# A change to a kernel

A Trainium2 kernel in raw Bass. Each change is traced through the code before it is run; then its result is given, and at the end why.

## The inputs

From the reference program:

~~~python
kernel_name = 'mk_xattn_ffn_d2_seqx_r8_c9b1b0'
~~~

The reference program's inputs, by name, type and shape:

~~~text
x: float32 [4, 512, 128]
ctx_768: float32 [4, 77, 96]
L0_xattn_Wq: float32 [128, 128]
L0_xattn_bq: float32 [128]
L0_xattn_Wk: float32 [96, 128]
L0_xattn_bk: float32 [128]
L0_xattn_Wv: float32 [96, 128]
L0_xattn_bv: float32 [128]
L0_xattn_Wo: float32 [128, 128]
L0_xattn_bo: float32 [128]
L0_ffn_Ws1: float32 [128, 64]
L0_ffn_Ws2: float32 [64, 128]
L0_ffn_W1: float32 [8, 128, 64]
L0_ffn_W2: float32 [8, 64, 128]
L0_ffn_Wr: float32 [128, 8]
L1_xattn_Wq: float32 [128, 128]
L1_xattn_bq: float32 [128]
L1_xattn_Wk: float32 [96, 128]
L1_xattn_bk: float32 [128]
L1_xattn_Wv: float32 [96, 128]
L1_xattn_bv: float32 [128]
L1_ffn_Ws: float32 [128, 8]
L1_ffn_bs: float32 [8]
L1_ffn_W1: float32 [8, 128, 512]
L1_ffn_b1: float32 [8, 512]
L1_ffn_W2: float32 [8, 512, 128]
L1_ffn_b2: float32 [8, 128]
~~~

## The kernel

This version passes the check below. Parts that the changes do not touch are left out, as marked.

~~~python
from contextlib import ExitStack
import numpy as np
import concourse.bass as bass
from concourse import mybir
F32 = mybir.dt.float32
BF16 = mybir.dt.bfloat16
F16 = mybir.dt.float16
I32 = mybir.dt.int32
U16 = mybir.dt.uint16
ALU = mybir.AluOpType
ACT = mybir.ActivationFunctionType
X = mybir.AxisListType.X
P = 128
B, T, D = 4, 512, 128
J = T // P
# ... lines 16 to 23 left out
GC = -(-GK // P)
CW = -(-GK // GC)
CH = G * GC
PAIRS = J * G // 2
WINDOW = max(c * CW % NK for c in range(GC)) + CW
GD = GH * HD
E, F = 8, 512
# ... lines 31 to 43 left out
NG = len(GROUPS)
# ... lines 45 to 47 left out
INDEX_GROUPS = ((0, 1), (1, 4), (4, 8))
# ... lines 49 to 56 left out
               1: {0: (0, 1), 1: (2,), 5: (3,), 7: (4,), 8: (5,), 9: (6,), 10: (7,)},
               2: {0: (0, 1), 1: (2,), 5: (3,), 6: (4,), 7: (5,), 9: (6,), 10: (7,)}}
MAXIMA_SLOTS = {0: PIECE_SLOTS[0], 1: PIECE_SLOTS[1], 2: {0: (0, 1), 2: (2,), 5: (3,), 6: (4,), 7: (5,), 9: (6,), 10: (7,)}}
TURN_SLOTS = {0: {9: (0, 1), 11: (2,)}, 1: {10: (0, 1), 11: (2,)}, 2: {8: (0, 1), 10: (2,)}}
# ... lines 61 to 68 stand in the diff
    r = np.arange(P)
    ident = np.eye(P, dtype=np.float32)
    head_mask = (r[:, None] // HD == np.arange(H)[None]).astype(np.float32)
    part_mask = (r[:, None] % GD // HD == np.arange(GH)[None]).astype(np.float32)
    rows = np.arange(GC)[None, :, None] * CW + r[:, None, None]
    own_head = (rows // NK == np.arange(GD)[None, None] // HD) & (r[:, None, None] < CW) & (rows < GK)
    value_mask = own_head.astype(np.float32).reshape(P, GC * GD)
    slot = np.stack([r + P * s for s in range(SH)], 1).astype(np.float32)
    c32 = np.concatenate([ident, head_mask, value_mask, slot], 1)
    prefix = (r[:, None] <= r[None]).astype(np.float32)
    same = r[:, None] // NT == r[None] // NT
    before = (same & (r[:, None] % NT < r[None] % NT)).astype(np.float32)
    ones = np.ones((P, P), np.float32)
    same = same.astype(np.float32)
    slots = np.broadcast_to(np.arange(CAP, dtype=np.float32), (P, CAP))
    neg = -1.0 * (np.arange(HK)[None] // NK == np.arange(H)[:, None]).astype(np.float32)
    c16 = np.ascontiguousarray(np.concatenate([ident, prefix, before, ones, same, slots], 1).view(np.uint16)[:, 1::2])
# ... lines 86 to 92 left out
    cbits = np.broadcast_to(bits.reshape(1, -1), (P, bits.size))
# ... lines 94 to 98 left out
def program(nc, a, out):
    NSTEP = BITS // FAST
    K = 1 << FAST
    with ExitStack() as ctx:
        def sb(name, shape, dt=F32):
            return ctx.enter_context(nc.sbuf_tensor(name, shape, dt))
        def sem(name):
            return ctx.enter_context(nc.semaphore(name))
# ... lines 107 to 111 left out
        ident = c32[:, 0:P]
# ... lines 113 to 121 left out
        ident16, prefix, before, ones16, same16 = (c16[:, i * P:(i + 1) * P] for i in range(5))
# ... lines 123 to 155 left out
        pT = sb("pT", [P, 2, CH, T])
# ... lines 157 to 183 left out
        lg = sb("lg", [P, 2, J, E])
        lm = sb("lm", [P, 2, J])
        prob = sb("prob", [P, E, NT])
        probT = sb("probT", [P, P])
# ... lines 188 to 193 stand in the diff
        enough = sb("enough", [P, 1], BF16)
        cand = sb("cand", [P, K])
        follow = sb("follow", [P, K, K])
        ge = sb("ge", [P, 2, E, NT], BF16)
# ... lines 198 to 213 left out
        xin = pT[:, 0, 0:5, :].rearrange("p a t -> p (a t)")[:, 0:E * SH * ROW].rearrange("p (e s n) -> p e s n", e=E, s=SH)
# ... lines 215 to 219 left out
        hg = pT[:, 1, 0:4, :].rearrange("p a t -> p (a t)").rearrange("p (u c n) -> p u c n", u=2, c=FC)
        y = pT[:, 1, 4:8, :].rearrange("p a t -> p (a t)").rearrange("p (e s n) -> p e s n", e=E, s=SH)
        ST_ps = bank[2:4]
        flag_ps = bank[6][0:1, 511:512]
        tail2_ps, tail1_ps, prep_ps = bank[4], bank[5:7], bank[7]
# ... lines 225 to 229 left out
        spread_ps = [bank[7], bank[7], bank[5], bank[4]]
# ... lines 231 to 265 left out
        hid_ps_done, hid_done, hid2_done = (sem(n) for n in ("hid_ps_done", "hid_done", "hid2_done"))
        ffn_ps_done, res2_done = sem("ffn_ps_done"), sem("res2_done")
        s1_ps_done, sub1_done, exp1_done = (sem(n) for n in ("s1_ps_done", "sub1_done", "exp1_done"))
        p1T_ps_done, p1T_done, o1_ps_done, res3_done, r1_done = (sem(n) for n in ("p1T_ps_done", "p1T_done", "o1_ps_done", "res3_done", "r1_done"))
        lg1_ps_done, sub2_done, exp2_done, prob_done = sem("lg1_ps_done"), sem("sub2_done"), sem("exp2_done"), sem("prob_done")
        ge_done, cnt_ps_done = sem("ge_done"), sem("cnt_ps_done")
        rep_done, spread_ps_done, spread_done, mark_done, act_count_done = (
            sem(n) for n in ("rep_done", "spread_ps_done", "spread_done", "mark_done", "act_count_done"))
        probT_ps_done, part_ps_done, chosenT_done = sem("probT_ps_done"), sem("part_ps_done"), sem("chosenT_done")
        chosen_done, chosenT_ps_done, pre_done, base_ps_done, cumx_done, idx_ps_done, idx_done = (
            sem(n) for n in ("chosen_done", "chosenT_ps_done", "pre_done", "base_ps_done", "cumx_done", "idx_ps_done", "idx_done"))
        xinT_ps_done, xinT_done, h_ps_done, gelu_done, y_ps_done, y_done = (
            sem(n) for n in ("xinT_ps_done", "xinT_done", "h_ps_done", "gelu_done", "y_ps_done", "y_done"))
        half_set, own_base_done, onehot_done = sem("half_set"), sem("own_base_done"), sem("onehot_done")
# ... lines 280 to 307 left out
        TILE = PREFIX + (
            ("clip", 6), ("exp", 1), ("weigh", 4), ("weights_T", CH), ("weights_copy", GC), ("attend", CH), ("attended", 4),
            ("att_T", 1), ("att_copy", 1), ("project", 1), ("add_att", 3), ("rstd1", 2), ("norm1", 1), ("turn1", 1), ("turned1", 1),
# ... lines 311 to 313 left out
        TILE += (
            ("stats2", 2), ("rstd2", 2), ("norm2", 1), ("turn2", 1), ("turned2", 1), ("query1", 1), ("queried1", 1), ("score1", 1),
            ("shift1", 3), ("exp1", 1), ("weigh1", 3), ("weights1_T", 1), ("weights1_copy", 1), ("attend1", 1), ("add_att1", 3),
            ("rstd3", 2), ("norm3", 1), ("turn3", 1), ("turned3", 1), ("route1", 1), ("shift2", 3), ("exp2", 1), ("share", 8),
# ... lines 318 to 335 left out
        arena0, arena1 = (pT[:, u].rearrange("p c t -> p (c t)") for u in range(2))
# ... lines 337 to 366 left out
        def prefix_stages(eng, stages, at, i):
            if eng is nc.vector:
                go = Turns(eng, stages, "fetch", at)
                go(); go.end(eng.tensor_copy(spans["x"], x[:, bass.ds(i, 1), :].rearrange("p o d -> p (o d)")))
                go(); go.end(eng.tensor_tensor(kbd, kT[:, bass.ds(i // J, 1), :].broadcast_to([P, H, NK]),
                                               head_mask.unsqueeze(2).broadcast_to([P, H, NK]), ALU.mult))
# ... lines 373 to 379 left out
            if eng is nc.tensor:
                go = Turns(eng, stages, "turn0", at)
                go(); go.end(eng.transpose(bank[0][:, 0:P], spans["n"], ident))
# ... lines 383 to 423 left out
        def run_tile(eng, i):
# ... lines 425 to 428 left out
            if eng is nc.vector:
# ... lines 430 to 435 left out
                go(); go.end(eng.tensor_tensor(heads, heads, spans["m"].unsqueeze(2).broadcast_to([P, H, NK]), ALU.subtract))
# ... lines 437 to 439 left out
                go(); go.end(eng.tensor_tensor(heads, heads, spans["den"].unsqueeze(2).broadcast_to([P, H, NK]), ALU.mult))
# ... lines 441 to 472 left out
                go = stage("weigh1")
# ... lines 474 to 484 left out
                go = stage("share")
# ... lines 486 to 492 left out
                go(); go.end(eng.tensor_tensor(prob[:, :, bass.ds(i, 1)], spans["a"].unsqueeze(2), spans["b"].unsqueeze(2), ALU.add))
# ... lines 494 to 496 left out
            if eng is nc.tensor:
                go = stage("weights_T")
                for c in range(GC):
                    for g in range(G):
                        o = g * GK + c * CW
                        go(); go.end(eng.transpose(bank[5 + c][0:CW, g * P:(g + 1) * P], spans["w"][:, o:o + CW], ident))
# ... lines 503 to 509 left out
                def turned(name, b, src, rows=P):
                    go = stage(name)
                    go(); go.end(eng.transpose(bank[b][0:rows, 0:P], src, ident))
# ... lines 513 to 516 left out
                product("project", bank[0][:, 0:D], spans["nT"], w_q[:, 2, :])
# ... lines 518 to 525 left out
                turned("weights1_T", 1, spans["w"][:, 0:NK], NK)
                product("attend1", bank[0][:, 0:D], spans["wT"][0:NK, 0:P], spans["v1"][0:NK, :])
                turned("turn3", 0, spans["n"])
                product("route1", bank[1][:, 0:E], spans["nT"], w_r[:, 1, :])
            if eng is nc.scalar:
                def one(name, to, src, func=ACT.Copy, **more):
                    go = stage(name)
                    go(); go.end(eng.activation(to, src, func, **more))
# ... lines 534 to 558 left out
        def _(sp):
# ... lines 560 to 570 left out
            sp.dma_start(bo_rows[:], a["L0_xattn_bo"].rearrange("(o d) -> o d", o=1).broadcast_to([P, D])).then_inc(ld_bo, 16)
# ... lines 572 to 576 left out
            sp.dma_start(bs_rows[:], a["L1_ffn_bs"].rearrange("(o d) -> o d", o=1).broadcast_to([P, E])).then_inc(ld_rt, 16)
# ... lines 578 to 593 left out
            sp.dma_start(b2_rows[:], a["L1_ffn_b2"].rearrange("(o e) d -> o e d", o=1).broadcast_to([P, E, D])).then_inc(ld_b2, 16)
# ... lines 595 to 619 left out
        def _(act):
# ... lines 621 to 625 left out
            def copy_T(n, u, ps, j0=0, j1=J):
                cols = slice(j0 * P, j1 * P)
                act.wait_ge(xnT_ps_done[n], u + 1)
                nc.scalar.copy(xnT[:, n, cols], ps[:, cols]).then_inc(xnT_done[n], 1)
# ... lines 630 to 641 left out
            copy_T(0, 0, prep_ps)
# ... lines 643 to 652 left out
            copy_T(0, 1, prep_ps)
# ... lines 654 to 656 left out
            q_high(1)
            def hidden(t, u, j0, j1, ps):
                cols = slice(j0 * P, (j0 + j1) // 2 * P)
                act.wait_ge(hid_ps_done, 2 * (u + 1))
# ... lines 661 to 672 stand in the diff
                nc.scalar.copy(p1T[:, cols], ps[0:NK, cols]).then_inc(p1T_done, 1)
            def share_exp(t, u, j0, j1):
                act.wait_ge(sub2_done, u + 1)
                nc.scalar.activation(lg[:, t % 2, j0:j1], lg[:, t % 2, j0:j1], ACT.Exp).then_inc(exp2_done, 1)
            def spread_out(t):
                act.wait_ge(spread_ps_done, t + 1)
                if t == 0:
                    act.wait_ge(o_ps_done, B - 1)
                nc.scalar.copy(spread[:, t, :], spread_ps[t]).then_inc(spread_done, 1)
            for ph in range(B):
                b = ph
                for s in range(SLOTS):
# ... lines 685 to 690 stand in the diff
                    if b < B - 1:
                        n = chunk_rows(s // G)
                        nc.scalar.activation(pT[0:n, b % 2, s, :], ST_ps[s % 2][0:n, :], ACT.Exp).then_inc(exp_done, 1)
                    else:
                        half, i0 = 2 * s // SLOTS, s * PIECES % CH
                        n = chunk_rows(i0 // G)
                        nc.scalar.activation(pT[0:n, b % 2, i0:i0 + PIECES, half * HT:(half + 1) * HT],
                                             ST_ps[s % 2][0:n, :].rearrange("p (i t) -> p i t", i=PIECES), ACT.Exp).then_inc(exp_done, 1)
                    if b + 2 < B and s == prep_slot(b):
                        copy_T(0, b + 2, prep_ps)
# ... lines 701 to 723 left out
                    t = ph - 1
                    if t >= 0 and s == step_slot(ph, "turn"):
                        copy_T(1, t, tail1_ps[0])
# ... lines 727 to 739 stand in the diff
            (ua, a0, a1, aps, aps1), (ub, b0, b1_, bps, bps1) = units(B - 1)
            t = B - 2
# ... lines 742 to 761 stand in the diff
            act.wait_ge(spread_ps_done, UNITS)
            for i in range(LEVELS):
                act.wait_ge(mark_done, i + 1)
                nc.scalar.activation(marks[:, 1, :].rearrange("p (b t) -> p b t", b=ACT_T), counted_ps, ACT.Sign, bias=mark[:, i % 2:i % 2 + 1],
                                     scale=-1.0, accum_out=found[:, 1:2]).then_inc(act_count_done, 1)
            nc.scalar.activation(idle[:, 0:1], half_neg[:, 0:1], ACT.Gelu_apprx_tanh)
            def experts(again):
                for k, (e, h0, h1) in enumerate(GROUPS):
                    n, rows = again * NG + k, slice(h0 * P, h1 * P)
                    act.wait_ge(xinT_ps_done, n + 1)
                    nc.scalar.copy(xinT[:, k % 2, rows], bank[k % 2][:, rows]).then_inc(xinT_done, 1)
                    if n >= 2:
                        act.wait_ge(y_ps_done, n - 1)
                    for c in range(FC):
                        act.wait_ge(h_ps_done, n * FC + c + 1)
                        nc.scalar.activation(hg[:, k % 2, c, rows], bank[2 + c][:, rows], ACT.Gelu_apprx_tanh,
# ... lines 778 to 803 left out
        def _(pe):
# ... lines 805 to 813 left out
            def warm(n, b):
                for _ in range(n):
                    pe.matmul(bank[b][:, :], ident16, c16[:, 0:4 * P], start=True, stop=True)
# ... lines 817 to 819 left out
            def transposes(n, b, ps, j0=0, j1=J):
                src = xn if n == 0 else res[:, b * J:(b + 1) * J, :]
                for j in range(j0, j1):
                    ins = pe.transpose(ps[:, j * P:(j + 1) * P], src[:, j, :], ident)
# ... lines 824 to 837 left out
            def scores(b, u):
# ... lines 839 to 851 left out
                for k in range(2):
                    rows = slice((g0 + k) * GD, (g0 + k + 1) * GD)
                    pe.matmul(bank[to + k][:, 0:GK], q_hi[rows, b % 2, j * P:(j + 1) * P], k_max[rows, b].rearrange("p h k -> p (h k)"),
# ... lines 855 to 893 left out
            def attend(b, c):
# ... lines 895 to 904 left out
                for to, of in ((den_ps, value_mask), (O_ps, None)):
                    for g in range(G):
                        lhsT = v8[0:n, b, c, g, :] if of is None else of[0:n, c, :]
                        ins = pe.matmul(to[g * GD:(g + 1) * GD, :], lhsT, pT[0:n, b % 2, c * G + g, :], start=(c == 0),
# ... lines 909 to 911 left out
            def attend_half(half, c):
# ... lines 913 to 920 left out
                for to, by in ((den_ps, value_mask), (O_ps, None)):
                    for g in range(G):
                        lhsT = v8[0:n, b, c, g, :] if by is None else by[0:n, c, :]
                        ins = pe.matmul(to[g * GD:(g + 1) * GD, of], lhsT, pT[0:n, b % 2, c * G + g, of], start=(c == 0),
                                        stop=(c == GC - 1), tile_position=(0, g * GD))
                    if c == GC - 1:
                        ins.then_inc(den_ps_done if to is den_ps else o_ps_done, 1)
            def spreads(t, u, j0, j1):
# ... lines 929 to 936 stand in the diff
                if u == 0:
                    pe.wait_ge(ld_q, 48)
                for j in range(j0, j1):
                    ins = pe.matmul(ps[1][:, j * P:(j + 1) * P], attT[:, j * P:(j + 1) * P], w_q[:, 2, :], start=True, stop=True)
                ins.then_inc(wo_ps_done, 1)
            def residual_T(n, t, u, ps, j0=0, j1=J):
                pe.wait_ge((None, res1_done, res2_done, res3_done)[n], u + 1)
                if n == 2 and t == 0:
                    pe.wait_ge(once_done, 6)
                elif n == 2 and t < B - 2:
                    pe.wait_ge(sub2_done, t)
                transposes(n, t, ps, j0, j1)
            def hidden(u, j0, j1, ps):
                pe.wait_ge(xnT_done[1], u + 1)
                jm = (j0 + j1) // 2
                for k, (ja, jb) in enumerate(((j0, jm), (jm, j1))):
                    pe.matmul(ps[1][k * F0:(k + 1) * F0, j0 * P:jm * P], w_c[:, 0:F0], xnT[:, 1, ja * P:jb * P], start=True, stop=True,
                              tile_position=(0, k * F0)).then_inc(hid_ps_done, 1)
            def shared(u, j0, j1, ps):
                pe.wait_ge(hid2_done, u + 1)
                jm = (j0 + j1) // 2
                for j in range(j0, jm):
                    for k in range(2):
                        rows = slice(k * F0, (k + 1) * F0)
                        ins = pe.matmul(ps[1 - k][:, j * P:(j + 1) * P], hid2[rows, j * P:(j + 1) * P], w_s2[rows, :], start=True, stop=True,
                                        tile_position=(k * F0, 0))
                        if j == jm - 1:
                            ins.then_inc(ffn_ps_done, 1)
            def scores1(t, u, j0, j1, ps):
                pe.wait_ge(xnT_done[2], u + 1)
                for j in range(j0, j1):
                    ins = pe.matmul(ps[:, j * NK:(j + 1) * NK], xnT[:, 2, j * P:(j + 1) * P], key_map[:, t, :], start=True, stop=True)
                ins.then_inc(s1_ps_done, 1)
            def weights1_T(u, j0, j1, ps):
                pe.wait_ge(exp1_done, u + 1)
                for j in range(j0, j1):
                    ins = pe.transpose(ps[0:NK, j * P:(j + 1) * P], p1[:, j, :], ident)
                ins.then_inc(p1T_ps_done, 1)
            def attend1(t, u, j0, j1, ps):
# ... lines 976 to 979 left out
            def route1(u, j0, j1, ps):
                pe.wait_ge(xnT_done[3], u + 1)
                for j in range(j0, j1):
                    ins = pe.matmul(logits(ps)[:, j, :], xnT[:, 3, j * P:(j + 1) * P], w_c[:, F0:F0 + E], start=True, stop=True)
                ins.then_inc(lg1_ps_done, 1)
# ... lines 985 to 988 left out
            for b in range(B):
                ins = pe.transpose(tail1_ps[1][0:DC, b * NK:(b + 1) * NK], ctx_in[:, b, :], ident[0:NK, 0:NK])
# ... lines 991 to 1019 left out
            for ph in range(B):
                b = ph
                for s in range(SLOTS):
# ... lines 1023 to 1025 left out
                        maxima_T(b, J - 1)
                    t = ph - 2
                    if t >= 0 and s == 0:
                        residual_T(2, t, t, tail2_ps)
# ... lines 1030 to 1035 stand in the diff
                        attend(t, s + 1)
                    scores_T(b, s)
                    if b + 2 < B and s == prep_slot(b):
                        prep_T(b + 2)
                    if b + 2 < B and s == prep_slot(b) + 1:
                        prep_q(b + 2)
                    if b + 1 < B:
                        if s in FILL[b]:
# ... lines 1044 to 1048 left out
                            warm(n, to)
# ... lines 1050 to 1072 left out
                    if b == 0 and s == 9:
                        pe.wait_ge(once_done, 2)
                        pe.wait_ge(ld_b1, 16)
                        pe.transpose(tail2_ps[:, 0:E * FC], b1_rows[:], ident[0:E * FC, 0:E * FC]).then_inc(once_ps_done, 1)
# ... lines 1077 to 1085 left out
                        pe.wait_ge(once_done, 4)
                        pe.matmul(tail2_ps[:, 0:B * NK], wq1_T[:], k1T[:].rearrange("p b k -> p (b k)"), start=True,
                                  stop=True).then_inc(once_ps_done, 1)
                    if b == 1 and s == 6:
# ... lines 1090 to 1095 stand in the diff
                        residual_T(1, t, t, tail1_ps[0])
                    if t >= 0 and s == step_slot(ph, "hidden"):
                        hidden(t, 0, J, tail1_ps)
                    if ph == B - 1 and 5 <= s < 5 + GC:
                        attend_half(0, s - 5)
# ... lines 1101 to 1115 stand in the diff
                    if ph == B - 1 and s == 10:
                        attend_half(1, 0)
                    if s == 11:
                        if ph == B - 1:
                            pe.wait_ge(spread_done, 1)
                            residual_T(2, B - 2, B - 2, prep_ps)
                            project(B - 1, 0, J // 2, units(B - 1)[0][3])
                            attend_half(1, 1)
                        elif b >= 1:
                            attend(b, 0)
            (ua, a0, a1, aps, aps1), (ub, b0, b1_, bps, bps1) = units(B - 1)
            t = B - 2
            attend_half(1, 2)
# ... lines 1129 to 1173 stand in the diff
                for i in range(LEVELS):
                    warm(8, 0)
                    pe.wait_ge(ge_done, i + 1)
                    if i == 0:
                        pe.wait_ge(spread_done, ACT_T)
                    pe.matmul(level_ps, same16, enough[:], start=True, stop=True).then_inc(cnt_ps_done, 1)
                    if i == 0:
                        pe.transpose(bank[7][:, 0:P], prob[:].rearrange("p e t -> p (e t)"), ident).then_inc(probT_ps_done, 1)
            def threshold():
                pe.transpose(bank[7][:, 0:P], prob[:].rearrange("p e t -> p (e t)"), ident).then_inc(probT_ps_done, 1)
# ... lines 1184 to 1186 left out
            def indices(again):
                if not again:
                    warm(4, 0)
# ... lines 1190 to 1192 left out
                if not again:
                    warm(5, 0)
                pe.wait_ge(onehot_done, again + 1)
                for g, (e0, e1) in enumerate(INDEX_GROUPS):
                    if g == 2 and not again:
                        warm(4, 5)
# ... lines 1199 to 1205 left out
                if not again:
                    warm(7, 5)
            def rows_T(again, k):
# ... lines 1209 to 1217 left out
                for h in range(h0, h1):
                    ins = pe.transpose(bank[k % 2][:, h * P:(h + 1) * P], xin[:, e, h, 0:D], ident)
                ins.then_inc(xinT_ps_done, 1)
            def experts(again):
                rows_T(again, 0)
                for k, (e, h0, h1) in enumerate(GROUPS):
                    n, rows = again * NG + k, slice(h0 * P, h1 * P)
# ... lines 1225 to 1228 left out
                    for c in range(FC):
                        if n >= 1:
                            pe.wait_ge(gelu_done, (n - 1) * FC + c + 1)
                        pe.matmul(bank[2 + c][:, rows], w1[:, e, c * P:(c + 1) * P], xinT[:, k % 2, rows], start=True,
# ... lines 1233 to 1276 left out
        def _(dve):
# ... lines 1278 to 1282 left out
            def ln_stats(n, t, src, j0=0, j1=J):
                for j in range(j0, j1):
                    ins = dve.bn_stats(stats[:, n, j, :], src[:, j, :])
# ... lines 1286 to 1299 left out
            def add_shared(t, u, j0, j1, ps):
                dve.wait_ge(ffn_ps_done, 2 * (u + 1))
                dve.wait_ge(rstd_done[1], u + 1)
                jm = (j0 + j1) // 2
                for j in range(j0, j1):
                    of = ps[1][:, j * P:(j + 1) * P] if j < jm else ps[0][:, (j - jm + j0) * P:(j - jm + j0 + 1) * P]
                    ins = dve.scalar_tensor_tensor(res[:, t * J + j, :], of, gain1[:, t * J + j:t * J + j + 1],
                                                   res[:, t * J + j, :], ALU.mult, ALU.add)
                ins.then_inc(res2_done, 1)
# ... lines 1309 to 1311 left out
            def scale1(t, u, j0, j1, ps):
                dve.wait_ge(s1_ps_done, u + 1)
                dve.wait_ge(rstd_done[2], u + 1)
                if t == 0:
                    dve.wait_ge(once_done, 6)
                for j in range(j0, j1):
                    ins = dve.scalar_tensor_tensor(p1[:, j], ps[:, j * NK:(j + 1) * NK], rstd[:, 2, j:j + 1], key_bias[:, t, :],
                                                   ALU.mult, ALU.add)
                settle(ins)
                dve.tensor_reduce(m1[:, t % 2, j0:j1], p1[:, j0:j1], X, ALU.min).then_inc(sub1_done, 1)
            def inverse1(t, u, j0, j1):
                dve.wait_ge(exp1_done, u + 1)
                dve.reciprocal(r1[:, t % 2, j0:j1], den1[:, t % 2, j0:j1]).then_inc(r1_done, 1)
            def add_attention1(t, u, j0, j1, ps):
                dve.wait_ge(o1_ps_done, u + 1)
                dve.wait_ge(r1_done, u + 1)
                for j in range(j0, j1):
                    ins = dve.scalar_tensor_tensor(res[:, t * J + j, :], ps[:, j * P:(j + 1) * P],
                                                   r1[:, t % 2, j:j + 1], res[:, t * J + j, :], ALU.mult, ALU.add)
                ins.then_inc(res3_done, 1)
            def stats3(t, u, j0, j1):
                dve.wait_ge(res3_done, u + 1)
                if t >= 2:
                    dve.wait_ge(row_done, t - 1)
                ln_stats(3, t, rtiles(t), j0, j1)
            def scale2(t, u, j0, j1, ps):
                dve.wait_ge(lg1_ps_done, u + 1)
                dve.wait_ge(rstd_done[3], u + 1)
                l, m = lg[:, t % 2, j0:j1], lm[:, t % 2, j0:j1]
                for j in range(j0, j1):
                    ins = dve.scalar_tensor_tensor(lg[:, t % 2, j], logits(ps)[:, j, :], rstd[:, moments(3, t), j:j + 1], bs_rows[:],
                                                   ALU.mult, ALU.add)
                settle(ins)
                settle(dve.tensor_reduce(m, l, X, ALU.max))
                dve.tensor_tensor(l, l, m.unsqueeze(2).broadcast_to([P, j1 - j0, E]), ALU.subtract).then_inc(sub2_done, 1)
            def share(t, u, j0, j1):
                dve.wait_ge(exp2_done, u + 1)
                l, m = lg[:, t % 2, j0:j1], lm[:, t % 2, j0:j1]
# ... lines 1350 to 1358 stand in the diff
                if t >= 2:
                    dve.wait_ge(rows_out[t - 2], 16)
                dve.tensor_tensor(xrow[:, t % 2, js, D:ROW], lg[:, t % 2, js], lm[:, t % 2, js].unsqueeze(2).broadcast_to([P, j1 - j0, E]),
                                  ALU.mult).then_inc(prob_done, 1)
                dve.wait_ge(prob_done, u + 1)
                dve.tensor_copy(prob[:, :, t * J + j0:t * J + j1].rearrange("p e j -> p j e"), xrow[:, t % 2, js, D:ROW])
# ... lines 1365 to 1395 left out
            def values_out(b):
                dve.wait_ge(v_ps_done, b + 1)
                for c in range(GC):
                    ins = dve.tensor_tensor(v8[0:CW, b, c], v_ps[:, c * D:(c + 1) * D].rearrange("p (g d) -> p g d", g=G),
                                            value_mask[0:CW, c, :].unsqueeze(1).broadcast_to([CW, G, GD]), ALU.mult)
# ... lines 1401 to 1408 left out
            with nc.allow_low_precision("a shift of the exponent that numerator and denominator share"):
# ... lines 1410 to 1417 left out
                dve.tensor_copy(w_k4[:], w_kv[:, 0, :].rearrange("p (g d) -> p g d", g=G).unsqueeze(2).broadcast_to([DC + 1, G, 4, GD])
# ... lines 1419 to 1423 left out
                dve.tensor_scalar(mark[:, 0:1], level, 1.0 / RK, None, ALU.mult).then_inc(mark_done, 1)
                dve.tensor_scalar(slot_mid[:], slot_no[:, SH - 1:SH], 0.5, None, ALU.add)
                dve.tensor_scalar(centre[:], ident, 1.0 / P, None, ALU.subtract).then_inc(centre_done, 1)
# ... lines 1427 to 1432 left out
                for ph in range(B):
                    b = ph
                    for s in range(SLOTS):
# ... lines 1436 to 1440 left out
                        early = b >= 1 and s < 2
                        if b + 1 < B and early:
                            for u in MAXIMA_SLOTS[b].get(s, ()):
# ... lines 1444 to 1449 stand in the diff
                        if b + 1 < B and not early:
                            for u in MAXIMA_SLOTS[b].get(s, ()):
                                maxima(b + 1, u)
# ... lines 1453 to 1458 left out
                        if b == 0 and s == 6:
                            dve.wait_ge(ld_q, 48)
                            dve.tensor_scalar(bq_rows[:], ident, 0.0, b_q[:, 1:2], ALU.mult, ALU.add).then_inc(centre_done, 1)
                        t = ph - 1
                        if t >= 0 and s == step_slot(ph, "project"):
# ... lines 1464 to 1469 left out
                            normalise(B - 1, B - 1, 0, J // 2)
                        if t >= 0 and s == step_slot(ph, "shared"):
                            add_shared(t, t, 0, J, tail1_ps)
# ... lines 1473 to 1491 stand in the diff
                stats1(B - 1, ua, a0, a1)
# ... lines 1493 to 1520 stand in the diff
                share_rows(B - 1, ua, a0, a1)
                share_rows(B - 1, ub, b0, b1_)
                def search():
                    dve.wait_ge(spread_done, B // 2)
                    for i in range(LEVELS):
# ... lines 1526 to 1529 left out
                        dve.wait_ge(act_count_done, i + 1)
# ... lines 1531 to 1538 left out
                        if i + 1 < LEVELS:
                            dve.scalar_tensor_tensor(after, level_ps, width, after, ALU.mult, ALU.add).then_inc(mark_done, 1)
                        settle(dve.scalar_tensor_tensor(low, level_ps, width, low, ALU.mult, ALU.add))
                def threshold():
# ... lines 1543 to 1548 left out
                    for i in range(NSTEP):
# ... lines 1550 to 1553 left out
                        settle(dve.tensor_tensor(follow[:].bitcast(I32), cand[:].bitcast(I32).unsqueeze(2).broadcast_to([P, K, K]),
                                                 bits[:, i + 1, :].unsqueeze(1).broadcast_to([P, K, K]), ALU.bitwise_or))
                        dve.wait_ge(cnt_ps_done, LEVELS + i + 1)
                        settle(dve.scalar_tensor_tensor(survivors[:], bank[6][:, 0:K].unsqueeze(2).broadcast_to([P, K, K]), CAP - 0.5,
                                                        follow[:], ALU.is_ge, ALU.mult))
                        settle(dve.tensor_reduce(cand[:], survivors[:].rearrange("p j k -> p k j"), X, ALU.max))
                def indices(again):
# ... lines 1561 to 1567 left out
                    for g, (e0, e1) in enumerate(INDEX_GROUPS):
                        dve.wait_ge(idx_ps_done, again * len(INDEX_GROUPS) + g + 1)
                        last = g == len(INDEX_GROUPS) - 1
                        for h0, h1 in ((0, 1), (1, SH)) if g == 0 else ((0, SH),):
                            for e in range(e0, e1):
                                for h in range(h0, h1 - last):
# ... lines 1574 to 1576 left out
                            for h in range(h0, h1):
                                signs = last and h == SH - 1
# ... lines 1579 to 1630 left out
                with dve.If(dve.value_load(flag[0:1, 0:1], min_val=0, max_val=1) > 0):
# ... lines 1632 to 1661 left out
                    settle(dve.tensor_tensor(rank[:], rank[:], need.unsqueeze(2).broadcast_to([P, E, NT]), ALU.is_lt))
# ... lines 1663 to 1669 left out
        def _(pool):
# ... lines 1671 to 1683 left out
            def rows(t, u, j0=0, j1=J):
                pool.wait_ge(rstd_done[3], u + 1)
                if t >= 2:
                    pool.wait_ge(rows_out[t - 2], 16)
                m = moments(3, t)
                for j in range(j0, j1):
                    ins = nc.gpsimd.tensor_scalar(xrow[:, t % 2, j, 0:D], res[:, t * J + j, :], mv[:, m, j, 0:1], rstd[:, m, j:j + 1],
                                                  ALU.subtract, ALU.mult)
                ins.then_inc(row_done, 1)
            def stack_keys(b):
                nc.gpsimd.tensor_tensor(k_stack[:, b], k_parts[:, :, b, :].unsqueeze(2).broadcast_to([P, G, GH, NK]),
                                        part_mask.unsqueeze(1).unsqueeze(3).broadcast_to([P, G, GH, NK]), ALU.mult).then_inc(k_stack_done, 1)
            def residual(b):
                nc.gpsimd.tensor_tensor(res[:, b * J:(b + 1) * J, :], x[:, b * J:(b + 1) * J, :],
                                        bo_rows[:].unsqueeze(1).broadcast_to([P, J, D]), ALU.add).then_inc(res0_done, 1)
            def repeat_share(t):
                pool.wait_ge(prob_done, t + 1)
                if t == 0:
                    pool.wait_ge(o_ps_done, B - 1)
                else:
                    pool.wait_ge(spread_ps_done, t)
                nc.gpsimd.tensor_copy(rep_rows, xrow[:, t % 2, :, D:ROW].unsqueeze(3).broadcast_to([P, J, E, RK])).then_inc(rep_done, 1)
            pool.wait_ge(half_set, 1)
            def mask_keys(b0, b1):
                nc.gpsimd.tensor_tensor(k_max[:, b0:b1], kT[:, b0:b1, :].unsqueeze(2).broadcast_to([P, b1 - b0, GH, NK]),
                                        part_mask.unsqueeze(1).unsqueeze(3).broadcast_to([P, b1 - b0, GH, NK]), ALU.mult).then_inc(k_max_done, 1)
# ... lines 1710 to 1735 left out
            for ph in range(B):
# ... lines 1737 to 1742 left out
                        stack_keys(ph + 1)
                if ph == B - 1:
                    repeat_share(0)
                if ph >= 1:
# ... lines 1747 to 1769 stand in the diff
            last_row = pool.to_reg(B * T - 1)
            def gather(again, e, h):
                if (e, h) == (0, 0):
                    pool.wait_ge(idx_first, again + 1)
# ... lines 1774 to 1784 left out
            def experts(again, first, last):
                for e in range(first, last):
# ... lines 1787 to 1817 left out
def kernel(**inputs):
# ... lines 1819 to 1822 left out
    for name, v in [(n, np.ascontiguousarray(inputs[n])) for n in _INS] + list(constants().items()):
        arrays[f"in_{name}"] = v
        args[name] = nc.dram_tensor(f"in_{name}", v.shape, mybir.dt.from_np(v.dtype), kind="ExternalInput").ap()
# ... lines 1826 to 1829 left out
~~~

## The check

Each version is built for the chip and then run in the instruction-level simulator with its race detector on. The run must end, and the outputs must be finite and agree with the reference within bounds. A version can fail by a data race, a semaphore race, a deadlock, NaN or inf, wrong values, a read of memory that it has not written, or a refusal by the build. The simulator fills memory that was never written with NaN and refuses most reads of bytes that still belong to an earlier tile.

## Change 1, to the kernel above

~~~diff
--- before.py
+++ after.py
@@ -61,8 +61,11 @@
 FILL = {0: {}, 1: {3: (2, 7), 8: (1, 4), 9: (1, 4), 10: (1, 4), 11: (1, 4)}, 2: {3: (2, 7), 4: (2, 7)}}
 FILL_HALF = {0: {10: 2, 11: 2}, 1: {}, 2: {9: 1, 10: 2}}
 STEP_SLOTS = {"project": (6, 5, 5), "turn": (7, 6, 6), "hidden": (8, 7, 7), "shared": (10, 9, 9), "moments1": (6, 6, 6), "moments2": (10, 10, 10)}
+SECOND_SLOTS = {"scale1": (5, 1), "weights1": (7, 4), "inverse1": (7, 5), "attend1": (8, 6), "turn3": (9, 7), "route1": (10, 8), "scale2": (11, 9), "share": (11, 11)}
 def step_slot(ph, step):
     return STEP_SLOTS[step][ph - 1]
+def second_slot(ph, step):
+    return SECOND_SLOTS[step][ph - 2]
 def index_group(e):
     return [g for g, (e0, e1) in enumerate(INDEX_GROUPS) if e0 <= e < e1][0]
 def constants():
@@ -188,6 +191,8 @@
         spread = pT[:, 0, 5:5 + ACT_T, :]
         rep = pT[:, 0, 10, :]
         rep_rows = rep.rearrange("p (j e k) -> p j e k", j=J, e=E)
+        last_rep = pT[:, 0, 11, :]
+        last_rep_rows = last_rep.rearrange("p (j e k) -> p j e k", j=J, e=E)
         marks = pT[:, 0, 8:10, :].rearrange("p a t -> p (a t)").bitcast(BF16).rearrange("p (a t) -> p a t", a=2)
         search_state = sb("search_state", [P, 5])
         found, low, mark = search_state[:, 0:2], search_state[:, 2:3], search_state[:, 3:5]
@@ -661,12 +666,13 @@
                 nc.scalar.activation(hid[:, cols], ps[1][:, cols], ACT.Relu).then_inc(hid_done, 1)
                 act.wait_ge(hid_done, u + 1)
                 nc.scalar.activation(hid2[:, cols], hid[:, cols], ACT.Square).then_inc(hid2_done, 1)
-            def weigh1(t, u, j0, j1):
+            def weigh1(t, u, j0, j1, last=True):
                 act.wait_ge(sub1_done, u + 1)
                 for j in range(j0, j1):
                     ins = nc.scalar.activation(p1[:, j], p1[:, j], ACT.Exp, bias=m1[:, t % 2, j:j + 1], scale=-1.0,
                                                accum_out=den1[:, t % 2, j:j + 1])
-                ins.then_inc(exp1_done, 1)
+                if last:
+                    ins.then_inc(exp1_done, 1)
             def weights1_T(u, j0, j1, ps):
                 cols = slice(j0 * P, j1 * P)
                 act.wait_ge(p1T_ps_done, u + 1)
@@ -685,6 +691,8 @@
                     t = ph - 2
                     if t >= 0 and s == 0:
                         copy_T(2, t, tail2_ps)
+                    if ph == B - 1 and s == 1:
+                        weigh1(t, t, 0, J)
                     act.wait_ge(st_ps_done, b * CH + s + 1)
                     if b >= 2 and s == 0:
                         act.wait_ge(o_ps_done, b - 1)
@@ -727,13 +735,13 @@
                     if t >= 0 and s == step_slot(ph, "hidden"):
                         hidden(t, t, 0, J, tail1_ps)
                     t = ph - 2
-                    if t >= 0 and s == 6:
+                    if t >= 0 and ph < B - 1 and s == 6:
                         weigh1(t, t, 0, J)
-                    if t >= 0 and s == 7:
+                    if t >= 0 and s == second_slot(ph, "weights1"):
                         weights1_T(t, 0, J, tail2_ps)
-                    if t >= 0 and s == 9:
+                    if t >= 0 and s == second_slot(ph, "turn3"):
                         copy_T(3, t, tail2_ps)
-                    if t >= 0 and s == 11:
+                    if t >= 0 and s == (11 if ph < B - 1 else 10):
                         share_exp(t, t, 0, J)
                     if ph == B - 1 and s == 8:
                         spread_out(0)
@@ -742,20 +750,21 @@
             copy_T(2, t, prep_ps)
             copy_T(1, ua, aps[0], a0, a1)
             hidden(B - 1, ua, a0, a1, aps)
-            weigh1(t, t, 0, J)
+            spread_out(1)
+            weigh1(t, t, 0, J // 2, False)
             copy_T(1, ub, bps[0], b0, b1_)
+            weigh1(t, t, J // 2, J)
+            hidden(B - 1, ub, b0, b1_, bps)
+            copy_T(2, ua, aps1, a0, a1)
             weights1_T(t, 0, J, tail2_ps)
-            copy_T(2, ua, aps1, a0, a1)
-            hidden(B - 1, ub, b0, b1_, bps)
-            spread_out(1)
-            copy_T(3, t, tail2_ps)
             copy_T(2, ub, bps1, b0, b1_)
             weigh1(B - 1, ua, a0, a1)
+            weights1_T(ua, a0, a1, aps1)
+            copy_T(3, t, tail2_ps)
             weigh1(B - 1, ub, b0, b1_)
-            share_exp(t, t, 0, J)
-            weights1_T(ua, a0, a1, aps1)
             weights1_T(ub, b0, b1_, bps1)
             copy_T(3, ua, aps1, a0, a1)
+            share_exp(t, t, 0, J)
             copy_T(3, ub, bps1, b0, b1_)
             share_exp(B - 1, ua, a0, a1)
             share_exp(B - 1, ub, b0, b1_)
@@ -929,8 +938,9 @@
                 pe.wait_ge(rep_done, u + 1)
                 if t == B - 2:
                     pe.wait_ge(attT_done, UNITS)
+                src = last_rep if t == B - 1 else rep
                 for j in range(j0, j1):
-                    ins = pe.transpose(spread_ps[t][:, j * P:(j + 1) * P], rep[:, j * P:(j + 1) * P], ident)
+                    ins = pe.transpose(spread_ps[t][:, j * P:(j + 1) * P], src[:, j * P:(j + 1) * P], ident)
                 ins.then_inc(spread_ps_done, 1)
             def project(u, j0, j1, ps):
                 pe.wait_ge(attT_done, u + 1)
@@ -1030,6 +1040,8 @@
                     if b in (1, 2) and s == 0:
                         scores(b + 1, 0)
                     t = ph - 1
+                    if ph == B - 1 and s == 1:
+                        scores1(ph - 2, ph - 2, 0, J, tail2_ps)
                     if t == 0 and s < GC:
                         attend(t, s)
                     if t >= 1 and s < GC - 1:
@@ -1090,6 +1102,8 @@
                         pe.wait_ge(once_done, 5)
                         pe.matmul(tail2_ps[:, 0:B * NK], bq_rows[:], k1T[:].rearrange("p b k -> p (b k)"), start=True,
                                   stop=True).then_inc(once_ps_done, 1)
+                    if ph >= 2 and s == second_slot(ph, "weights1") and ph == B - 1:
+                        weights1_T(ph - 2, 0, J, tail2_ps)
                     if t >= 0 and s == step_slot(ph, "project"):
                         project(t, 0, J, tail1_ps)
                     if t >= 0 and s == step_slot(ph, "turn"):
@@ -1101,15 +1115,15 @@
                     if t >= 0 and s == step_slot(ph, "shared"):
                         shared(t, 0, J, tail1_ps)
                     t = ph - 2
-                    if t >= 0 and s == 1:
+                    if t >= 0 and ph < B - 1 and s == 1:
                         scores1(t, t, 0, J, tail2_ps)
-                    if t >= 0 and s == 7:
+                    if t >= 0 and ph < B - 1 and s == second_slot(ph, "weights1"):
                         weights1_T(t, 0, J, tail2_ps)
-                    if t >= 0 and s == 8:
+                    if t >= 0 and s == second_slot(ph, "attend1"):
                         attend1(t, t, 0, J, tail2_ps)
-                    if t >= 0 and s == 9:
+                    if t >= 0 and s == second_slot(ph, "turn3"):
                         residual_T(3, t, t, tail2_ps)
-                    if t >= 0 and s == 10:
+                    if t >= 0 and s == second_slot(ph, "route1"):
                         route1(t, 0, J, tail2_ps)
                     if ph == B - 1 and s == 8:
                         spreads(0, 0, 0, J)
@@ -1129,45 +1143,43 @@
             residual_T(1, B - 1, ua, aps[0], a0, a1)
             pe.wait_ge(sub2_done, t)
             scores1(t, t, 0, J, tail2_ps)
+            hidden(ua, a0, a1, aps)
+            warm(2, 3)
+            project(ub, b0, b1_, bps)
+            shared(ua, a0, a1, aps)
+            spreads(1, 1, 0, J)
+            warm(3, 3)
+            residual_T(1, B - 1, ub, bps[0], b0, b1_)
             warm(1, 3)
-            hidden(ua, a0, a1, aps)
-            warm(3, 3)
-            project(ub, b0, b1_, bps)
-            warm(1, 3)
-            shared(ua, a0, a1, aps)
-            warm(2, 3)
-            residual_T(1, B - 1, ub, bps[0], b0, b1_)
-            warm(2, 3)
-            weights1_T(t, 0, J, tail2_ps)
             residual_T(2, B - 1, ua, aps1, a0, a1)
             hidden(ub, b0, b1_, bps)
-            warm(2, 3)
+            warm(1, 3)
+            weights1_T(t, 0, J, tail2_ps)
+            warm(1, 3)
+            shared(ub, b0, b1_, bps)
+            scores1(B - 1, ua, a0, a1, aps1)
             attend1(t, t, 0, J, tail2_ps)
-            scores1(B - 1, ua, a0, a1, aps1)
-            shared(ub, b0, b1_, bps)
-            spreads(1, 1, 0, J)
-            warm(2, 3)
-            residual_T(3, t, t, tail2_ps)
-            warm(2, 3)
             pe.wait_ge(spread_done, 2)
             residual_T(2, B - 1, ub, bps1, b0, b1_)
-            route1(t, 0, J, tail2_ps)
+            warm(2, 3)
             scores1(B - 1, ub, b0, b1_, bps1)
             warm(4, 3)
             weights1_T(ua, a0, a1, aps1)
-            warm(2, 3)
-            weights1_T(ub, b0, b1_, bps1)
+            residual_T(3, t, t, tail2_ps)
             warm(1, 3)
             attend1(B - 1, ua, a0, a1, aps1)
+            route1(t, 0, J, tail2_ps)
+            weights1_T(ub, b0, b1_, bps1)
+            residual_T(3, B - 1, ua, aps1, a0, a1)
+            warm(1, 3)
             attend1(B - 1, ub, b0, b1_, bps1)
+            route1(ua, a0, a1, aps1)
+            warm(1, 3)
+            residual_T(3, B - 1, ub, bps1, b0, b1_)
             warm(2, 3)
-            residual_T(3, B - 1, ua, aps1, a0, a1)
-            warm(3, 3)
-            residual_T(3, B - 1, ub, bps1, b0, b1_)
-            route1(ua, a0, a1, aps1)
+            route1(ub, b0, b1_, bps1)
+            warm(5, 3)
             spreads(t, t, 0, J)
-            route1(ub, b0, b1_, bps1)
-            warm(4, 3)
             spreads(B - 1, ua, a0, a1)
             spreads(B - 1, ub, b0, b1_)
             def search():
@@ -1350,9 +1362,8 @@
                 settle(dve.tensor_reduce(m, l, X, ALU.add))
                 settle(dve.reciprocal(m, m))
                 if t == B - 1:
-                    dve.wait_ge(spread_ps_done, B - 1)
                     shape = [P, j1 - j0, E, RK]
-                    dve.tensor_tensor(rep_rows[:, j0:j1], l.unsqueeze(3).broadcast_to(shape),
+                    dve.tensor_tensor(last_rep_rows[:, j0:j1], l.unsqueeze(3).broadcast_to(shape),
                                       m.unsqueeze(2).unsqueeze(3).broadcast_to(shape), ALU.mult).then_inc(rep_done, 1)
             def share_rows(t, u, j0, j1):
                 js = slice(j0, j1)
@@ -1444,6 +1455,8 @@
                                 maxima(b + 1, u)
                                 if (b, u) == (1, 0):
                                     ln0_stats(3)
+                        if ph == B - 1 and s == second_slot(ph, "scale1"):
+                            scale1(ph - 2, ph - 2, 0, J, tail2_ps)
                         t = ph - 1
                         if t >= 0 and s == 2:
                             normalise(t, t, 0, J)
@@ -1473,19 +1486,19 @@
                         if t >= 0 and s == step_slot(ph, "moments2"):
                             stats2(t, t, 0, J)
                         t = ph - 2
-                        if t >= 0 and s == 5:
+                        if t >= 0 and ph < B - 1 and s == second_slot(ph, "scale1"):
                             scale1(t, t, 0, J, tail2_ps)
-                        if t >= 0 and s == 7:
+                        if t >= 0 and s == second_slot(ph, "inverse1"):
                             inverse1(t, t, 0, J)
-                        if t >= 0 and s == 8:
+                        if t >= 0 and s == (8 if ph < B - 1 else 7):
                             add_attention1(t, t, 0, J, tail2_ps)
-                        if t >= 0 and s == 9:
+                        if t >= 0 and s == (9 if ph < B - 1 else 7):
                             stats3(t, t, 0, J)
-                        if t >= 0 and s == 11:
+                        if t >= 0 and s == second_slot(ph, "scale2"):
                             scale2(t, t, 0, J, tail2_ps)
-                            if ph < B - 1:
-                                share(t, t, 0, J)
-                                share_rows(t, t, 0, J)
+                        if t >= 0 and s == second_slot(ph, "share"):
+                            share(t, t, 0, J)
+                            share_rows(t, t, 0, J)
                 (ua, a0, a1, aps, aps1), (ub, b0, b1_, bps, bps1) = units(B - 1)
                 t = B - 2
                 add_projection(B - 1, ua, a0, a1, aps)
@@ -1493,28 +1506,26 @@
                 normalise(B - 1, ub, b0, b1_)
                 scale1(t, t, 0, J, tail2_ps)
                 add_projection(B - 1, ub, b0, b1_, bps)
+                add_shared(B - 1, ua, a0, a1, aps)
                 stats1(B - 1, ub, b0, b1_)
-                add_shared(B - 1, ua, a0, a1, aps)
                 stats2(B - 1, ua, a0, a1)
-                share(t - 1, t - 1, 0, J)
-                share_rows(t - 1, t - 1, 0, J)
                 inverse1(t, t, 0, J)
-                add_attention1(t, t, 0, J, tail2_ps)
                 add_shared(B - 1, ub, b0, b1_, bps)
                 stats2(B - 1, ub, b0, b1_)
+                scale1(B - 1, ua, a0, a1, aps1)
+                add_attention1(t, t, 0, J, tail2_ps)
+                scale1(B - 1, ub, b0, b1_, bps1)
                 stats3(t, t, 0, J)
-                scale1(B - 1, ua, a0, a1, aps1)
-                scale1(B - 1, ub, b0, b1_, bps1)
+                inverse1(B - 1, ua, a0, a1)
+                add_attention1(B - 1, ua, a0, a1, aps1)
+                stats3(B - 1, ua, a0, a1)
+                inverse1(B - 1, ub, b0, b1_)
+                add_attention1(B - 1, ub, b0, b1_, bps1)
+                stats3(B - 1, ub, b0, b1_)
                 scale2(t, t, 0, J, tail2_ps)
-                inverse1(B - 1, ua, a0, a1)
+                scale2(B - 1, ua, a0, a1, aps1)
                 share(t, t, 0, J)
                 share_rows(t, t, 0, J)
-                inverse1(B - 1, ub, b0, b1_)
-                add_attention1(B - 1, ua, a0, a1, aps1)
-                stats3(B - 1, ua, a0, a1)
-                add_attention1(B - 1, ub, b0, b1_, bps1)
-                stats3(B - 1, ub, b0, b1_)
-                scale2(B - 1, ua, a0, a1, aps1)
                 scale2(B - 1, ub, b0, b1_, bps1)
                 share(B - 1, ua, a0, a1)
                 share(B - 1, ub, b0, b1_)
@@ -1747,23 +1758,25 @@
                     ln_rstd(1, ph - 1, ph - 1)
                 if ph >= 2:
                     ln_rstd(3, ph - 2, ph - 2)
+                if ph == B - 1:
+                    rows(1, 1)
                 if ph >= 1:
                     ln_rstd(2, ph - 1, ph - 1)
                 if ph == 2:
                     rows(0, 0)
+                if ph == B - 1:
+                    repeat_share(1)
             (ua, a0, a1, _, _), (ub, b0, b1_, _, _) = units(B - 1)
             t = B - 2
             ln_rstd(1, B - 1, ua, a0, a1)
-            rows(1, 1)
             ln_rstd(1, B - 1, ub, b0, b1_)
             ln_rstd(2, B - 1, ua, a0, a1)
-            repeat_share(1)
             ln_rstd(2, B - 1, ub, b0, b1_)
             ln_rstd(3, t, t)
-            rows(t, t)
-            repeat_share(t)
             ln_rstd(3, B - 1, ua, a0, a1)
             ln_rstd(3, B - 1, ub, b0, b1_)
+            repeat_share(t)
+            rows(t, t)
             rows(B - 1, ua, a0, a1)
             rows(B - 1, ub, b0, b1_)
             flat = out.rearrange("b t d -> (b t) d")
~~~

### Trace

1. Hunks in order.
- SECOND_SLOTS and `second_slot`: new indices for the second-layer steps at ph 2 and 3.
- `last_rep = pT[:, 0, 11, :]`: a new view beside `rep = pT[:, 0, 10, :]`.
- ACT `weigh1(..., last=True)`: can skip the `exp1_done` increment.
- ACT loop: weigh1 at ph 3 s 1; other steps at new slots; share_exp at s 10.
- ACT tail: reordered, with spread_out(1) earlier and weigh1(t) in two halves.
- PE `spreads`: reads last_rep for t == B-1.
- PE loop and tail: scores1, weights1_T, attend1, residual_T(3) and route1 move; tail reordered.
- DVE `share`: drops `dve.wait_ge(spread_ps_done, B - 1)`, writes last_rep, increments `rep_done`.
- DVE loop and tail: new slots; share and share_rows of t = 1 go into ph 3 s 11; tail reordered.
- Pool: rows(1,1) and repeat_share(1) go into ph 3; `repeat_share(t)` and rows(t,t) now follow both last ln_rstd(3) calls.

2. Do the ph 3 slots for t = 1 deadlock? The waits form this chain.
- ACT copy_T(2,1) at s 0 feeds PE scores1 at s 1, which waits `xnT_done[2] >= 2`.
- DVE scale1 at s 1 waits `s1_ps_done >= 2`. ACT weigh1 at s 1 waits `sub1_done >= 2`.
- PE weights1_T and the ACT copy are at s 4, attend1 at s 6, DVE add_attention1 at s 7.
- PE residual_T(3) and ACT copy_T(3) are at s 7, route1 at s 8, DVE scale2 at s 9, share_exp at s 10, share at s 11.

Each producer stands no later than its consumer in the printed order. Pool ln_rstd(3,1) needs stats3 at s 7, and it precedes ln_rstd(2,2), which needs stats2 at s 10. No cycle appears in printed lines.

3. Does the early spread_out(1) on ACT block? It needs `spread_ps_done >= 2`. PE spreads(1,1) follows shared(ua), which needs `hid2_done` from ACT hidden(ua), and that is before spread_out(1). It also needs `rep_done >= 2` from pool repeat_share(1), which waits `prob_done >= 2` from DVE s 11 and `spread_ps_done >= 1` from PE s 8. It also needs project(ub)'s attT_done, whose producer is left out. Bank 7 held residual_T(2, 2) for the ACT copy. PE scores1(2) waits `xnT_done[2] >= 3`, incremented by that copy, before spreads(1) overwrites the bank. Closed on printed lines.

4. Is the split weigh1 safe? weigh1(t, 0, J//2, False) exponentiates j = 0, 1 with no increment; the second call does j = 2, 3 and takes `exp1_done` to 3. The Trainium skill's ScalarE queue is strict FIFO, and the increment rides on the last activation. No consumer sees fewer than 3 before both halves are issued; the engine-attached completion is that of the later instruction, as in the four-j form.

5. The single buffers p1, p1T and xnT are next. scale1(B-1, ua) overwrites p1 columns after `s1_ps_done >= 4`. That increment comes from PE scores1(ua), which stands behind weights1_T(t) reading p1, and PE matmuls complete in program order. ACT writes p1T for ua only after PE weights1_T(ua), which is behind attend1(t). copy_T(3, ua) waits for residual_T(3, ua), which is behind route1(t). These close.

6. Is last_rep free and in range? ACT writes `pT[0:n, b % 2, s, :]` with s up to SLOTS-1, and `spread_out` at s 8 and the s == 11 branches show slot 11 exists. Batch 2 is the last user of half 0; its final attend is at ph 3, s = GC-2, giving `o_ps_done = 3`. DVE share(3) is downstream of `spread_done >= 2` on PE, whose first spread_out waited `o_ps_done, B - 1`, then of route1, exp2 and so on. xin covers chunks 0:5, spread starts at 5, marks is 8:10, rep is 10. Both unit writes use disjoint j ranges. The bytes themselves are ordered.

7. Counts on `rep_done` are next. Pool repeat_share(0), (1) and (2) give one each. DVE share(3, ua) and share(3, ub) give one each. PE spreads wait `rep_done >= u + 1`: u = 0, 1, 2 expect pool's three, u = 3, 4 expect DVE's two. This mapping needs pool's third increment before DVE's first.

In the old code, DVE waited `spread_ps_done >= 3` before its first increment. The third spread_ps_done comes from PE spreads(2,2), which itself had waited `rep_done >= 3`, so pool's third increment was necessarily first. That wait is removed.

8. Does another edge replace it? The waits on the path to DVE share(3, ua) include these.
- share itself: `dve.wait_ge(exp2_done, u + 1)` = 4. ACT share_exp(ua) waits `sub2_done >= 4`, from DVE scale2(ua).
- scale2(ua) and scale2(ub): `lg1_ps_done` 4 and 5. PE route1(ua) and route1(ub) both now stand before `spreads(t, t, 0, J)`, so they imply nothing about `rep_done >= 3`.
- scale2(ub): `rstd_done[3] >= 5`, from pool ln_rstd(3, ub). Pool issues this before repeat_share(2), so it says nothing about it.
- share_rows(2): `rows_out[0]`, a DMA of rows for t = 0. It sends `prob_done` to 3, which releases pool but waits for nothing from it afterwards.

Pool's repeat_share(2) waits `prob_done >= 3` and `spread_ps_done >= 2`, then copies [P, J, E, RK] and increments. After share_rows(2), DVE runs scale2(ub), then share(3, ua) with two settled small operations and the multiply. Nothing orders the two increments.

9. Follow it with values. rep_done stands at 2. Before pool finishes repeat_share(2), DVE share(3, ua) can raise it to 3. PE's `pe.wait_ge(rep_done, 3)` in spreads(2, 2) can then pass on DVE's increment while rep is still being written, or still holds t = 1. Likewise the wait for 4 can be met by DVE's two, or by pool's one and DVE's one. The wait is met by different increments depending on schedule. A read of rep racing pool's write follows from the same defect. A benign timing, with pool first, does not remove the unordered increments.

10. Remaining places. Pool rows(2,2) waits `rstd_done[3] >= 3` and `rows_out[0]`. stats3(3) needs `row_done >= 2`, now supplied by rows(1,1) in ph 3, so moving rows(2,2) later causes no cycle. spreads(3) writes bank 4 (tail2) after scale2(2), which DVE issues earlier; bank 5 against the unit banks depends on `units`, left out.

11. Forecast: the pipeline moves mostly close, and last_rep's bytes are safe. The removed `spread_ps_done` wait also kept the two incrementing engines of `rep_done` in order, and in the new order no printed edge does. This holds in the dependency graph on every schedule, while the resulting data race on rep is only possible under some timings. A semaphore race is the first failure expected.

Verdict before the run: it fails with a semaphore race (chance of passing: 7 in 100).

### Result

The version failed with a semaphore race.

~~~text
SemaphoreRace: DVE (I-3306) increments semaphore 216:rep_done from 3 to 4 and is not ordered after PE (I-1768)'s wait for it >= 3, which can be met by Pool (I-4390) (incremented it to 3) and also by this update: on hardware the wait may pass after either.
~~~

## Trying a fix

Steps 7 to 9 already found this. The message's DVE update from 3 to 4 is the first `rep_done` increment in `share(B - 1, ...)`; Pool's 3 is `repeat_share(2)`, and PE's wait is in `spreads(2, 2)`. DVE must follow Pool's increment; waiting on `rep_done` supplies that without awaiting the transposes.

~~~diff
--- before.py
+++ after.py
@@ -1363,4 +1363,5 @@
                 settle(dve.reciprocal(m, m))
                 if t == B - 1:
+                    dve.wait_ge(rep_done, B - 1)
                     shape = [P, j1 - j0, E, RK]
                     dve.tensor_tensor(last_rep_rows[:, j0:j1], l.unsqueeze(3).broadcast_to(shape),
~~~

DVE's two updates now come after all three Pool increments that PE's wait for 3 counts, so they cannot meet it early. Pool's third needs `prob_done` at 3, issued by `share_rows(2)` before this wait, and `spread_ps_done` at 2; neither needs `share(3)`, so no cycle appears. `last_rep` stays separate from `rep`. The remaining risk is a second fault in the reordered tail, for instance over bank reuse in left-out `units`. Chance of passing: 87 in 100.

The patched version passed the check.

The run confirms that ordering DVE's updates after Pool's third removes the race; the patched version was not run on a chip. This cures the fault and keeps `last_rep` and the reordered tail. It gives up one overlap: the multiply for the first unit cannot start before Pool's `repeat_share(2)` is finished, though their bytes are separate. For the second unit the wait adds nothing new, since DVE has already passed it.

## Why change 1 failed

The deciding rule is this: for a wait for at least a count, an increment that the wait did not count is safe when it is ordered after that wait, or after the increments that the wait counted; it races only when it is ordered after neither. The deleted `dve.wait_ge(spread_ps_done, B - 1)` had given the first of these, although its plain purpose was to protect `rep` from being overwritten. A chip could be harmed: PE could transpose `rep` before Pool has finished writing it (not run).

The trace in hindsight. The forecast was right. Steps 7 and 8 decided it: step 7 saw what the deleted wait had ordered, and step 8 went through remaining waits on DVE's path and found none of these downstream of Pool's third increment. Step 9's early pass of the wait for 3 is the message's case. One sentence of step 4 is false as worded: until both halves are issued every consumer sees fewer than 3, and what holds is that none sees 3 before then; the step's conclusion stands. Step 3 left the producer of `attT_done` open, so its "Closed on printed lines" claims too much, and step 10 left bank 5 open because `units` is not printed. The patched version keeps PE's order and passed, so in the simulator both doubts close.

To carry over. When a change deletes a wait, for instance because a buffer was split, check whether that wait also ordered increments from two engines on a shared counting semaphore. If it did, look for another edge from one engine's increment, or from the wait it serves, to the other engine's increment.
